# A change to a kernel

A Trainium2 kernel in raw Bass. Each change is traced through the code before it is run; then its result is given, and at the end why.

## The inputs

From the reference program:

~~~python
kernel_name = 'mk_recurrent_d1_jaxref_r4_60df3b'
~~~

The reference program's inputs, by name, type and shape:

~~~text
L0_attn_x: float32 [8, 512, 256]
L0_attn_w_q: float32 [256, 256]
L0_attn_w_k: float32 [256, 256]
L0_attn_w_v: float32 [256, 256]
L0_ffn_wqkv: float32 [2, 256, 1536]
L0_ffn_q_scale: float32 [2, 64]
L0_ffn_k_scale: float32 [2, 64]
L0_ffn_wo: float32 [2, 512, 256]
L0_ffn_ln_g: float32 [2, 256]
L0_ffn_ln_b: float32 [2, 256]
L0_ffn_w1: float32 [2, 256, 1364]
L0_ffn_b1: float32 [2, 1364]
L0_ffn_w2: float32 [2, 682, 256]
L0_ffn_b2: float32 [2, 256]
~~~

## The kernel

This version passes the check below. Parts that the changes do not touch are left out, as marked.

~~~python
import math
from contextlib import ExitStack
import numpy as np
import concourse.bass as bass
from concourse import mybir
ALU = mybir.AluOpType
ACT = mybir.ActivationFunctionType
AX = mybir.AxisListType
F32 = mybir.dt.float32
F32R = mybir.dt.float32r
BF16 = mybir.dt.bfloat16
P = 128
B, N, D = 8, 512, 256
TT = N // P
KD = D // P
HEADS, DH = 8, 64
INNER = HEADS * DH
HID = int(D * 4 * 2 / 3)
HFULL = HID // P
HREM = HID - HFULL * P
HT = HFULL + 1
# ... lines 22 to 30 left out
XW = 2 * (N + 4)
X1 = N + 4
NLE = "natural_log_exp_and_others"
SILU = "silu_and_others"
def ge(engine, sem, value):
    if not isinstance(value, int) or value > 0:
        engine.wait_ge(sem, value)
def at(ap, i):
    return ap[:, bass.ds(i, 1)]
def x_view(xT, b):
    return xT[:, bass.ds(b, 1), 0:2 * X1].rearrange("p b (k c) -> p (b k) c", k=KD)[:, :, 0:N]
def h_view(xT, b):
    return xT[:, bass.ds(b, 1), 0:2 * (X1 - 1)].rearrange("p b (k c) -> p (b k) c", k=KD)[:, :, 0:N]
# ... lines 44 to 47 left out
class Weights:
    def __init__(self, ctx, nc, io):
        def sb(name, shape, dt=F32):
            return ctx.enter_context(nc.sbuf_tensor("w_" + name, shape, dt))
# ... lines 52 to 54 left out
        self.w1_hi = sb("w1_hi", [P, KD, W1T * P], F32R)
# ... lines 56 to 60 left out
        self.w2_hi = sb("w2_hi", [P, HT, D], F32R)
        place = up32(nc.sbuf_base)
        self.w2_lo = sb("w2_lo", [P, HT, D], F32R)
        self.w2_raw = nc.alloc_sbuf_tensor_at("w_w2_raw", [P, HT, D], F32, offset=place)
        self.gcol = sb("g", [P, LAYERS, KD])
        self.bcol = sb("b", [P, LAYERS, KD])
# ... lines 67 to 71 left out
        names = ("wq_in0 wq_in1 w1_in small tabs w1pad w2pad wo_in wo_hi wo_lo w2_in w2_hi w2_lo b1pad wq_hi wq_lo w1_hi w1_lo").split()
        self.S = {n: ctx.enter_context(nc.semaphore("w_" + n)) for n in names}
# ... lines 74 to 76 left out
    def load_w1(self, sp, layer, stage):
        w1 = self.io["w1"][layer].rearrange("(k p) n -> p k n", p=P)
        sp.wait_ge(self.S["w1pad"], layer + 1)
        for s in range(2):
            sp.dma_start(stage[:, :, s * HFULL * P:(s + 1) * HFULL * P], w1[:, :, s * HID:s * HID + HFULL * P]).then_inc(self.S["w1_in"], 16)
            c = 2 * HFULL * P + s * GATE0
            sp.dma_start(stage[:, :, c:c + HREM], w1[:, :, s * HID + HFULL * P:(s + 1) * HID]).then_inc(self.S["w1_in"], 16)
    def load_wo(self, sp, layer):
        sp.dma_start(self.wo_raw[:, :, :], self.io["wo"][layer].rearrange("(k p) n -> p k n", p=P)).then_inc(self.S["wo_in"], 16)
    def load_w2(self, sp, layer):
        sp.dma_start(self.w2_raw[:, 0:HFULL, :], self.io["w2"][layer, 0:HFULL * P].rearrange("(k p) n -> p k n", p=P)).then_inc(self.S["w2_in"], 16)
        for p0 in (0, GATE0):
            sp.dma_start(self.w2_raw[p0:p0 + HREM, HFULL, :], self.io["w2"][layer, HFULL * P:HID]).then_inc(self.S["w2_in"], 16)
    def load_small(self, sp, scl, scls):
# ... lines 91 to 93 left out
        for l in range(LAYERS):
# ... lines 95 to 102 left out
            for dst, n in ((self.gcol, "ln_g"), (self.bcol, "ln_b"), (self.b2col, "b2")):
                sp.dma_start(dst[:, l, :], io[n][l].rearrange("(k p) -> p k", p=P), allow_slow_non_contiguous=True).then_inc(small, 16)
            b1 = io["b1"][l]
            for s in range(2):
                full = b1[s * HID:s * HID + HFULL * P].rearrange("(j p) -> p j", p=P)
                sp.dma_start(self.b1col[:, l, s * HFULL:(s + 1) * HFULL], full, allow_slow_non_contiguous=True).then_inc(small, 16)
                rest = b1[s * HID + HFULL * P:(s + 1) * HID].rearrange("(p j) -> p j", j=1)
                sp.dma_start(self.b1col[s * GATE0:s * GATE0 + HREM, l, 2 * HFULL:W1T], rest, allow_slow_non_contiguous=True).then_inc(small, 16)
# ... lines 111 to 116 left out
    def high_w1(self, act, layer, stage, k):
        act.wait_ge(self.S["w1_in"], 64 * (layer + 1))
        act.activation(self.w1_hi[:, k, :], stage[:, k, :], ACT.Copy).then_inc(self.S["w1_hi"], 1)
    def low_wqkv(self, dve, layer, stage, c):
        dve.wait_ge(self.S["wq_hi"], 3 * layer + c + 1)
        cols = slice(c * INNER, (c + 1) * INNER)
        dve.tensor_tensor(self.wq_lo[:, :, cols], stage[:, :, cols], self.wq_hi[:, :, cols].bitcast(F32), ALU.subtract).then_inc(self.S["wq_lo"], 1)
    def low_w1(self, dve, layer, stage, k):
        dve.wait_ge(self.S["w1_hi"], KD * layer + k + 1)
        dve.tensor_tensor(self.w1_lo[:, k, :], stage[:, k, :], self.w1_hi[:, k, :].bitcast(F32), ALU.subtract).then_inc(self.S["w1_lo"], 1)
# ... lines 127 to 129 left out
    def low_wo(self, dve, layer):
        dve.wait_ge(self.S["wo_hi"], layer + 1)
        dve.tensor_tensor(self.wo_lo[:, :, :], self.wo_raw[:, :, :], self.wo_hi[:, :, :].bitcast(F32), ALU.subtract).then_inc(self.S["wo_lo"], 1)
    def w2_parts(self, layer):
        return ((slice(0, P), slice(0, HT)),) if layer == 0 else ((slice(0, P), slice(0, HFULL)), (slice(0, HREM), slice(HFULL, HT)),
                                                                   (slice(GATE0, GATE0 + HREM), slice(HFULL, HT)))
# ... lines 136 to 140 left out
    def low_w2(self, dve, layer):
        dve.wait_ge(self.S["w2_hi"], layer + 1)
        for r, k in self.w2_parts(layer):
            last = dve.tensor_tensor(self.w2_lo[r, k, :], self.w2_raw[r, k, :], self.w2_hi[r, k, :].bitcast(F32), ALU.subtract)
        last.then_inc(self.S["w2_lo"], 1)
class Shared:
    def __init__(self, ctx, nc):
        def sb(name, shape, dt=F32):
            place = up32(nc.sbuf_base)
            return place, ctx.enter_context(nc.sbuf_tensor("l_" + name, shape, dt))
        def pb(name, n=1):
            return ctx.enter_context(nc.psum_tensor("l_" + name, [P, 512 * n], F32))
        self.att_at, self.att = sb("att", [P, 2, B * TT * D])
        self.ffn_at, self.ffn = sb("ffn", [P, 6, N])
        self.u_hi_at, self.u_hi = sb("u_hi", [P, HT, N], F32R)
        self.u_lo_at, self.u_lo = sb("u_lo", [P, HT, N], F32R)
        self.zero = sb("zero", [P, 1])[1]
        self.ring = [pb("ring0"), pb("ring1")]
        self.psS = pb("psS", 2)
        self.psP = pb("psP", 2)
        self.psF = pb("psF", 2)
# ... lines 162 to 172 left out
def attention_programs(nc, ctx, io, W, C, xT, ident, identb, ones, epsc, first_high, first_low, first_projection,
                       first_squares, first_inverse, first_zeros, first_rotation):
    def small(name, shape, dt=F32):
        return ctx.enter_context(nc.sbuf_tensor(name, shape, dt))
    def sem(name):
        return ctx.enter_context(nc.semaphore("a_" + name))
# ... lines 179 to 199 left out
    back = Places(nc, C.u_hi_at, HT * N * 4)
    Pr = back.sb("a_p", [P, TT, N])
    V = back.sb("a_v", [P, TT, D])
    back = Places(nc, C.u_lo_at, HT * N * 4)
# ... lines 204 to 214 left out
    psS = (C.psS[:, 0:512], C.psS[:, 512:1024])
    psP = (C.psF[:, 0:512], C.psF[:, 512:1024])
    psT, psO = C.psP[:, 0:512], C.psP[:, 512:1024]
    w_bank = (psS[0], psS[1], psT)
    qkT_bank = (psT, psP[0])
    names = ("id_in id_bf consts w_in0 w_in1 w_in2 c_in w_tr w_hi w_lo x_in0 bn agg lnv rstd xn xT_ps xT_hi xT_sb xT_lo "
             "proj_ps t2_done t1_done rot_done qkT_ps qkT_sb s_ps m_bias exp_done "
             "rinv_done pT_ps pT_sb o_ps").split()
    S = {n: sem(n) for n in names}
# ... lines 224 to 240 left out
    def sync(sp):
        sp.dma_start(x_in[:, :, :], x_v[0]).then_inc(S["x_in0"], 16)
        for j, w in enumerate(("wq", "wk", "wv")):
            if j == 0:
                sp.dma_start(ident[:, :], io["ident"]).then_inc(S["id_in"], 16)
# ... lines 246 to 269 left out
    def gpsimd(pool):
        pool.wait_ge(S["c_in"], 48)
        def layer_tables():
            pool.wait_ge(WS["small"], W.SMALL)
            for l in range(LAYERS):
                for tab, s in ((W.cosT, scl), (W.sinT, scls)):
                    rows = tab[:, l].rearrange("p t j d -> p t (j d)")
                    pool.tensor_tensor(rows, rows, s[:, l].rearrange("p j d -> p (j d)").unsqueeze(1).broadcast_to([P, TT, 2 * DH]), ALU.mult).then_inc(WS["tabs"], 1)
        def step(i, front, back):
            if front:
                for t in range(TT):
# ... lines 281 to 285 left out
                    pool.tensor_tensor(dst[:, :, :, 0], src[:, :, :, 1], tab[:, :, :, 0], ALU.mult).then_inc(S["t2_done"], 1)
                    pool.tensor_tensor(dst[:, :, :, 1], src[:, :, :, 0], tab[:, :, :, 1], ALU.mult).then_inc(S["t2_done"], 1)
            if isinstance(i, int) and B - 3 <= i < B:
                pool.wait_ge(S["rot_done"], TT * (i + 1))
            if isinstance(i, int) and i == B - 3:
# ... lines 291 to 293 left out
                pool.memset(stage1[:, :, 2 * HFULL * P:], 0.0).then_inc(WS["w1pad"], 1)
# ... lines 295 to 303 left out
    def scalar(act):
# ... lines 305 to 313 left out
        def norm(i):
            ge(act, S["agg"], i + 1)
            act.activation(lnv[:, :], mv[:, :, 1], ACT.Ln, bias=epsc[:, 0:1]).then_inc(S["lnv"], 1)
            ge(act, S["lnv"], i + 1)
            act.activation(rstd[:, :], lnv[:, :], ACT.Exp, scale=-0.5).then_inc(S["rstd"], 1)
# ... lines 319 to 322 left out
        def copy_x(i):
            ge(act, S["xT_lo"], KD * i + 1)
            act.activation(xT[:, bass.ds(i, 1), X1:X1 + N], ring[1][:, :].unsqueeze(1), ACT.Copy).then_inc(S["xT_sb"], 1)
        def softmax(i, t):
            w = (t + 1) * P
            ge(act, S["m_bias"], TT * (i - 1) + t + 1)
            act.activation(Pr[:, t, 0:w], psS[t % 2][:, 0:w], ACT.Exp, bias=nb[:, t:t + 1],
                           accum_out=sums[:, t:t + 1]).then_inc(S["exp_done"], 1)
        def out(i, t, bank=psO):
# ... lines 332 to 335 left out
            act.activation(O[:, t, :], bank[:, 0:D], ACT.Copy, scale=rinv[:, t:t + 1]).then_inc(S["o_sb"], 1)
# ... lines 337 to 352 left out
        def step(i, front, back):
# ... lines 354 to 390 left out
            if back:
                out(i, 3, psO if front else psS[0])
# ... lines 393 to 405 left out
        for j in range(3):
            act.wait_ge(S["w_tr"], j + 1)
            act.activation(whi[:, :, j * D:(j + 1) * D], w_bank[j][:, :].rearrange("p (k o) -> p k o", k=KD), ACT.Copy,
                           scale=w_scale[j]).then_inc(S["w_hi"], 1)
        pipeline(act, step)
    def vector(dve):
        dve.memset(epsc[:, :], EPS).then_inc(S["consts"], 1)
        dve.memset(ones[:, :], 1.0 / D)
        dve.memset(xT[:, :, X1 - 1], 0.0)
        dve.memset(W.b1col[:, :, :], 0.0).then_inc(WS["b1pad"], 1)
        dve.memset(W.w2_raw[:, HFULL, :], 0.0).then_inc(WS["w2pad"], 1)
# ... lines 417 to 428 left out
        def normal(i):
            ge(dve, S["rstd"], i + 1)
            for t in range(TT):
                last = dve.tensor_scalar(xn[:, t, :], x_in[:, t, :], mv[:, t, 0:1], rstd[:, t:t + 1], ALU.subtract, ALU.mult)
            last.then_inc(S["xn"], 1)
        def low(i):
            ge(dve, S["xT_ps"], i + 1)
            for k in (1, 0):
                ge(dve, S["xT_hi"], KD * i + KD - k)
                dve.tensor_tensor(hlo[:, k, :], ring[k][:, :], hhi[:, k, :].bitcast(F32), ALU.subtract).then_inc(S["xT_lo"], 1)
            dve.tensor_copy(xT[:, bass.ds(i, 1), 0:N], ring[0][:, :].unsqueeze(1)).then_inc(S["xT_sb"], 1)
        def rotate(i, t, between=None):
# ... lines 441 to 443 left out
            dve.tensor_tensor(r, raw[:, t % 2, :].rearrange("p (q d) -> p q d", q=2), tab, ALU.mult).then_inc(S["t1_done"], 1)
# ... lines 445 to 448 left out
            dve.tensor_tensor(rot[:, t, :], rot[:, t, :], t2[:, t % 2, :], ALU.add).then_inc(S["rot_done"], 1)
        def maxima(i, t):
            n = TT * (i - 1) + t + 1
            ge(dve, S["s_ps"], n)
            dve.tensor_reduce(nb[:, t:t + 1], psS[t % 2][:, 0:(t + 1) * P], AX.X, ALU.max, negate=True).then_inc(S["m_bias"], 1)
# ... lines 454 to 456 left out
        def p_copy(i, t):
            w = (t + 1) * P
            ge(dve, S["pT_ps"], TT * (i - 1) + t + 1)
            dve.tensor_copy(PT[:, t, 0:w], psP[t % 2][:, 0:w]).then_inc(S["pT_sb"], 1)
# ... lines 461 to 503 left out
        dve.tensor_copy(identb[:, :], ident[:, :]).then_inc(S["id_bf"], 1)
        for j in range(3):
            dve.wait_ge(S["w_hi"], j + 1)
            part = slice(j * D, (j + 1) * D)
            dve.scalar_tensor_tensor(out=wlo[:, :, part], in0=w_bank[j][:, :].rearrange("p (k o) -> p k o", k=KD), scalar=w_scale[j],
                                     in1=whi[:, :, part].bitcast(F32), op0=ALU.mult, op1=ALU.subtract).then_inc(S["w_lo"], 1)
        dve.wait_ge(S["c_in"], 48)
        pipeline(dve, step)
    def tensor(pe):
        pe.wait_ge(S["id_in"], 16)
        for j in range(3):
            pe.wait_ge(S[f"w_in{j}"], 16)
            for k in range(KD):
                for o in range(KD):
                    last = pe.transpose(w_bank[j][:, k * D + o * P:k * D + (o + 1) * P],
                                        wraw[:, KD * j + o, k * P:(k + 1) * P], ident[:, :])
            last.then_inc(S["w_tr"], 1)
        def x_transposes(i):
            ge(pe, S["xn"], i + 1)
            for k in range(KD):
                ge(pe, S["proj_sb"], TILES * i + k - 1 if not isinstance(i, int) or i else 0)
                for t in range(TT):
                    last = pe.transpose(ring[k][:, t * P:(t + 1) * P], xn[:, t, k * P:(k + 1) * P], ident[:, :])
# ... lines 527 to 544 left out
        def qk_transposes(i, t):
# ... lines 546 to 548 left out
            for a in range(2 * KD):
                last = pe.transpose(qkT_bank[t % 2][:, a * P:(a + 1) * P], rot[:, t, a * P:(a + 1) * P], ident[:, :])
            last.then_inc(S["qkT_ps"], 1)
        def scores(i, t):
# ... lines 553 to 556 left out
            for k in range(KD):
                pe.matmul(psS[t % 2][:, 0:w], QK[:, k, t * P:(t + 1) * P], QK[:, KD + k, 0:w], start=(k == 0), stop=False, skip_group_check=True)
            pe.matmul(psS[t % 2][:, w - P:w], identb[:, :], maskT[:, N - P:N], start=False, stop=True, skip_group_check=True).then_inc(S["s_ps"], 1)
        def p_transposes(i, t):
# ... lines 561 to 563 left out
            for k in range(t + 1):
                last = pe.transpose(psP[t % 2][:, k * P:(k + 1) * P], Pr[:, t, k * P:(k + 1) * P], ident[:, :])
            last.then_inc(S["pT_ps"], 1)
        def values(i, t, bank=psO):
            ge(pe, S["pT_sb"], TT * (i - 1) + t + 1)
            ge(pe, S["proj_sb"], TILES * i)
            if t and bank is psO:
                ge(pe, S["o_sb"], TT * (i - 1) + t)
            for k in range(t + 1):
                last = pe.matmul(bank[:, 0:D], PT[:, t, k * P:(k + 1) * P], V[:, k, :], start=(k == 0), stop=(k == t))
            last.then_inc(S["o_ps"], 1)
        def step(i, front, back):
# ... lines 576 to 608 left out
            if back:
                values(i, 3, psO if front else psS[0])
# ... lines 611 to 621 left out
def layers_programs(nc, ctx, io, W, C, xT, ident, identb, ones, epsc):
    def sb(name, shape, dt=F32):
        return ctx.enter_context(nc.sbuf_tensor("l_" + name, shape, dt))
    def sem(name):
        return ctx.enter_context(nc.semaphore("l_" + name))
    QKW = 2 * INNER
    wq_hi, wq_lo, w1_hi, w1_lo = W.wq_hi, W.wq_lo, W.w1_hi, W.w1_lo
# ... lines 629 to 648 left out
    at_end = nc.alloc_sbuf_tensor_at("l_at_end", [P, 2 * KD, N], F32, offset=place)
    place, ffn_buf = C.ffn_at, C.ffn
    stage1 = ffn_buf[:, :, :].rearrange("p a b -> p (a b)")[:, 0:KD * W1T * P].rearrange("p (k n) -> p k n", k=KD)
    dF, sqF, rstdF = ffn_buf[:, 0:2, :], ffn_buf[:, 2:4, :], ffn_buf[:, 4, :]
    fhi, flo = (nc.alloc_sbuf_tensor_at("l_" + n, [P, KD, N], F32R, offset=place + 4 * a * N) for n, a in (("fhi", 2), ("flo", 4)))
    U_hi, U_lo = C.u_hi, C.u_lo
    between_units = [place[:, c * N:(c + 1) * N] for place in (probs[:, 1], probs[:, 0], rot[:, TT - 1]) for c in range(2)]
    def low_done(u, j):
        return (S["u_lo"], HFULL * u + j + 1) if j < HFULL else (S["u_lo_last"], u + 1)
    def high_done(i, j):
        return (S["u_hi"], HACT * (i - 1) + j + 1) if j < HACT else (S["u_hi_end"], (HT - HACT) * (i - 1) + j - HACT + 1)
    def gate_of(j, attn):
        return between_units[j] if attn else at_end[:, j % 4, :]
    QT = part(1, 2).rearrange("p (b c) -> p b c", b=INNER // P)
    stage = att[:, 1, 3 * QKW:3 * QKW + KD * 3 * INNER].rearrange("p (k n) -> p k n", k=KD)
    KT = part(0, 2).rearrange("p (b c) -> p b c", b=INNER // P)
    V = part(0, 3).rearrange("p (t c) -> p t c", t=TT)
    nb = sb("nb", [P, 3, TT])
    spare = sb("spare", [P, UNITS])
    sums = sb("sums", [P, 3, TT])
    rinv = sb("rinv", [P, 3, TT])
    ring, psS, psP, psF = C.ring, C.psS, C.psP, C.psF
    scores_of = (psS, psF)
    down_of = (ring[1][:, :], psS[:, 0:N])
    proj_of = (ring[0][:, :], ring[1][:, :], psP[:, 0:N], psP[:, N:2 * N])
    hidden_of = ((psF[:, 0:N], psF[:, N:2 * N]), (ring[0][:, :], ring[1][:, :]))
    names = ("zeros h_ready "
# ... lines 676 to 687 stand in the diff
        step(0, 0, None)
        with e.Fori(1, B - 1) as i:
            step(i, 0, 0)
        step(B - 1, 0, 0, True)
        step(B, 1, 0)
        with e.Fori(B + 1, 2 * B) as i:
            step(i, 1, 1)
        step(2 * B, None, 1)
    def chunk(pe, i, t, c, fresh=None):
        m, of = 0, 3 * t + c - 4
        if fresh is not None:
            pe.wait_ge(WS["wq_lo"], 3 * fresh + c + 1)
# ... lines 700 to 713 left out
    def square_of(act, i, t, c):
# ... lines 715 to 717 left out
        act.activation(sq[t % 2][:, c * INNER:(c + 1) * INNER], proj_of[(3 * t + c) % 4], ACT.Square).then_inc(S["sq_done"], 1)
    def inverse_norm(act, i, t):
# ... lines 720 to 723 left out
        act.activation(rn[:, t, :], lnq[:, t, :], ACT.Exp, scale=-0.5).then_inc(S["rn_done"], 1)
# ... lines 725 to 727 left out
    def turn_half(dve, i, t, l, j):
# ... lines 729 to 732 left out
        bank, own = proj_of[(3 * t + j) % 4], slice(j * INNER, (j + 1) * INNER)
        dve.tensor_tensor(heads_of(rot[:, t, own], HEADS), heads_of(bank, HEADS),
                          cosT[:, l, t, j, :].unsqueeze(1).broadcast_to([P, HEADS, DH]), ALU.mult)
        src = bank.rearrange("p (h s d) -> p h s d", h=HEADS, s=2)
        dst = t2[t % 2][:, own].rearrange("p (h s d) -> p h s d", h=HEADS, s=2)
        tab = sinT[:, l, t, j, :].rearrange("p (s d) -> p s d", s=2)
        for s in range(2):
            last = dve.tensor_tensor(dst[:, :, s, :], src[:, :, 1 - s, :], tab[:, s, :].unsqueeze(1).broadcast_to([P, HEADS, DH // 2]), ALU.mult)
        last.then_inc(S["turned"], 1)
    def sum_squares_of(dve, i, t):
        n = TT * i + t
        dve.tensor_reduce(ssq[:, t, 0, :], sq[t % 2].rearrange("p (h d) -> p h d", d=DH), AX.X, ALU.add).then_inc(S["ssq_done"], 1)
        ge(dve, S["ssq_done"], n + 1)
        dve.tensor_reduce(lnq[:, t, :], ssq[:, t].rearrange("p a c -> p c a"), AX.X, ALU.max).then_inc(S["clamped"], 1)
    def turned_of(t, attn_alone):
        return psF if attn_alone and t % 2 else psS
    def first_high(act):
        act.activation(hhi[:, :, :], h_view(xT, 0), ACT.Copy).then_inc(S["h_hi"], 1)
    def first_low(pool):
        ge(pool, S["h_hi"], 1)
        pool.tensor_tensor(hlo[:, :, :], h_view(xT, 0), hhi[:, :, :].bitcast(F32), ALU.subtract).then_inc(S["h_lo"], 1)
# ... lines 754 to 770 left out
    def sync(sp):
# ... lines 772 to 776 left out
        sp.wait_ge(S["w2_ps"], KD * B)
# ... lines 778 to 782 left out
        for b in range(B):
            out = io["out"][b].rearrange("(t p) d -> p t d", p=P)
            ge(sp, S["sum_done"], b + 1)
            if b < B - 1:
                sp.dma_start(out, xs[:, 0, b]).then_inc(S["out_done"], 16)
            else:
                sp.dma_start(out[:, :, 0:P], xs[:, 0, b, :, 0:P]).then_inc(S["out_done"], 16)
                ge(sp, S["sum_done"], B + 1)
                sp.dma_start(out[:, :, P:], xs[:, 0, b, :, P:]).then_inc(S["out_done"], 16)
        sp.wait_ge(S["out_done"], 16 * (B + 1))
    def gpsimd(pool):
        def add(i, t):
            n = TT * i + t + 1
            ge(pool, S["turned"], 2 * n)
            pool.tensor_tensor(rot[:, t, :], rot[:, t, :], t2[t % 2], ALU.add).then_inc(S["added"], 1)
        def scale(i, t):
# ... lines 799 to 802 left out
            pool.tensor_tensor(r, r, along(rn[:, t, :], DH), ALU.mult).then_inc(S["rot_done"], 1)
        def low(b, n):
            ge(pool, S["h_hi"], n)
            pool.tensor_tensor(hlo[:, :, :], h_view(xT, b), hhi[:, :, :].bitcast(F32), ALU.subtract).then_inc(S["h_lo"], 1)
        def u_high(i, j, attn):
            rows = P if j < HFULL else GATE0
            u = gate_of(j, attn)[0:rows, :]
            ge(pool, S["u_done"], HT * (i - 1) + j + 1)
            pool.tensor_tensor(U_hi[0:rows, j, :], u, C.zero[0:rows, :].broadcast_to([rows, N]), ALU.add).then_inc(high_done(i, j)[0], 1)
        def u_low(i, j, attn):
            rows = P if j < HFULL else GATE0
            ge(pool, *high_done(i, j))
            pool.tensor_tensor(U_lo[0:rows, j, :], gate_of(j, attn)[0:rows, :], U_hi[0:rows, j, :].bitcast(F32), ALU.subtract).then_inc(low_done(0, j)[0], 1)
        def step(i, la, lf, last=False):
            attn, ffn = la is not None, lf is not None
            def low_f():
                for k in range(KD):
                    ge(pool, S["affine_done"], KD * (i - 1) + k + 1)
                    last = pool.tensor_tensor(flo[:, k, :], dF[:, k], fhi[:, k, :].bitcast(F32), ALU.subtract)
                last.then_inc(S["f_lo"], 1)
            if attn and not ffn:
                pool.wait_ge(S["zeros"], 1)
                for t in range(TT):
                    add(i, t)
                    scale(i, t)
            if attn and ffn:
                add(i, 0)
                add(i, 1)
                scale(i, 0)
                scale(i, 1)
                low_f()
                add(i, 2)
                add(i, 3)
                scale(i, 2)
                scale(i, 3)
            if attn:
                low((i + 1) % B, i + 2)
            if attn and ffn:
                for j in range(HACT):
                    u_low(i, j, attn)
                for j in range(HACT, HT):
                    u_high(i, j, attn)
                u_low(i, HACT, attn)
            if attn:
                for u in range(UNITS):
                    ge(pool, S["rinv_done"], UNITS * i + u + 1)
                    inv = rinv[:, u % 3, :]
                    if u % 2:
                        pr = Pr[u % 3].rearrange("p (g c) -> p g c", g=4)
                        pool.tensor_tensor(pr, pr, along(inv, 2 * P), ALU.mult).then_inc(S["p_done"], 1)
                    else:
                        pr = Pr[u % 3].rearrange("p (h c) -> p h c", h=2)
                        inv = inv.rearrange("p (h t) -> p h t", h=2)
                        pool.tensor_tensor(pr[:, :, P:2 * P], pr[:, :, P:2 * P], inv[:, :, 0:1].broadcast_to([P, 2, P]), ALU.mult)
                        pool.tensor_tensor(pr[:, :, 2 * P:], pr[:, :, 2 * P:], inv[:, :, 1:2].broadcast_to([P, 2, 2 * P]), ALU.mult).then_inc(S["p_done"], 1)
        pipeline(pool, step)
    def scalar(act):
# ... lines 860 to 865 left out
        def high(b, n):
            ge(act, S["proj_ps"], 3 * TT * (n - 1))
            act.activation(hhi[:, :, :], h_view(xT, b), ACT.Copy).then_inc(S["h_hi"], 1)
# ... lines 869 to 871 left out
        def gelu(i, j, l, attn):
            u = i - 1
            ge(act, S["w1_ps"], HT * u + j + 1)
# ... lines 875 to 877 left out
            if j < HFULL:
                act.activation(gate_of(j, attn), gate, ACT.Gelu, bias=b1col[:, l, HFULL + j:HFULL + j + 1]).then_inc(S["gelu_done"], 1)
            else:
                act.activation(gate_of(j, attn)[0:GATE0, :], gate[GATE0:P, :], ACT.Gelu, bias=b1col[GATE0:P, l, 2 * HFULL:W1T]).then_inc(S["gelu_done"], 1)
        def u_high(i, j, attn):
            rows = P if j < HFULL else GATE0
            ge(act, S["u_done"], HT * (i - 1) + j + 1)
            act.activation(U_hi[0:rows, j, :], gate_of(j, attn)[0:rows, :], ACT.Copy).then_inc(high_done(i, j)[0], 1)
        def p_evac(i, u):
            ge(act, S["pT_ps"], UNITS * i + u + 1)
            if u >= 2:
                ge(act, S["o_ps"], PAIRS * i + u // 2)
            cols = columns_of(u)
            act.activation(PT[:, 0, cols], psP[:, 0:cols.stop - cols.start], ACT.Copy).then_inc(S["pT_sb0"], 1)
# ... lines 892 to 898 stand in the diff
        def softmax(i, u, ffn, blocks=range(4)):
            ge(act, S["pT_ps"], UNITS * i + u - 2)
            if ffn and u == 0:
                ge(act, *low_done(i - 1, 3))
            ps = scores_of[u % 2]
            for g in blocks:
                c0 = P if u % 2 == 0 and g % 2 == 0 else 0
                if g % 2 == 0:
                    ge(act, S["m_bias"], 2 * (UNITS * i + u) + g // 2 + 1)
                last = act.activation(Pr[u % 3][:, g * 2 * P + c0:(g + 1) * 2 * P], ps[:, g * 2 * P + c0:(g + 1) * 2 * P], ACT.Exp,
                                      bias=nb[:, u % 3, g:g + 1], scale=-1.0, accum_out=sums[:, u % 3, g:g + 1])
            if 3 in blocks:
                last.then_inc(S["exp_done"], 1)
        def step(i, la, lf, last=False):
            attn, ffn = la is not None, lf is not None
            turn = attn and ffn and la != lf
            def square():
                ge(act, S["d_done"], i)
                act.activation(sqF[:, :, :], dF, ACT.Square).then_inc(S["sqF_done"], 1)
            def inverse_deviation():
                ge(act, S["var_ps"], i)
                act.activation(rstdF[:, :], psF[:, N:2 * N], ACT.Ln, bias=epsc[:, 0:1]).then_inc(S["lnF_done"], 1)
                ge(act, S["lnF_done"], i)
                act.activation(psF[:, 0:N], rstdF[:, :], ACT.Exp, scale=-0.5).then_inc(S["rstdF_done"], 1)
            def high_f():
                ge(act, S["hn_done"], i)
                for k in range(KD):
                    last = act.activation(fhi[:, k, :], dF[:, k], ACT.Identity, scale=W.gcol[:, lf, k:k + 1], bias=W.bcol[:, lf, k:k + 1])
                last.then_inc(S["f_hi"], 1)
            def affine(k):
# ... lines 929 to 945 stand in the diff
                    if j:
# ... lines 947 to 953 stand in the diff
                evacuate(i, 0)
                square()
            if attn:
                evacuate(i, 1, ffn)
            if attn and ffn:
                inverse_deviation()
            if attn:
                square_of(act, i, 2, 0)
                inverse_norm(act, i, 1)
                square_of(act, i, 2, 1)
            if attn and ffn:
                high_f()
# ... lines 966 to 968 left out
            if attn and ffn:
                affine(0)
# ... lines 971 to 973 left out
            if attn and ffn:
                affine(1)
# ... lines 976 to 979 left out
            for j in range(HT):
                if ffn:
                    gelu(i, j, lf, attn)
# ... lines 983 to 1014 left out
    def vector(dve):
# ... lines 1016 to 1021 left out
        def gated(i, j, l, attn):
            ge(dve, S["gelu_done"], HT * (i - 1) + j + 1)
            gate, value = hidden_of[j % 2]
            u = gate_of(j, attn)
            if j < HFULL:
                dve.scalar_tensor_tensor(out=u, in0=value, scalar=b1col[:, l, j:j + 1], in1=u,
                                         op0=ALU.add, op1=ALU.mult).then_inc(S["u_done"], 1)
            else:
                dve.scalar_tensor_tensor(out=u[0:GATE0, :], in0=gate[0:GATE0, :], scalar=b1col[0:GATE0, l, 2 * HFULL:W1T],
                                         in1=u[0:GATE0, :], op0=ALU.add, op1=ALU.mult).then_inc(S["u_done"], 1)
        def u_low(i, j, attn):
            rows = P if j < HFULL else GATE0
            ge(dve, *high_done(i, j))
            low = U_lo[:, j, :] if j < HFULL else U_hi[GATE0:P, j, :]
            dve.tensor_tensor(low, gate_of(j, attn)[0:rows, :], U_hi[0:rows, j, :].bitcast(F32), ALU.subtract).then_inc(low_done(0, j)[0], 1)
        def add_ffn(i, c, l):
            ge(dve, S["w2_ps"], KD * (i - 1) + c + 1)
            xk = xT[:, bass.ds(i - 1 - B * l, 1), c * X1:c * X1 + N]
            dve.scalar_tensor_tensor(out=xk, in0=down_of[c].unsqueeze(1), scalar=b2col[:, l, c:c + 1], in1=xk,
                                     op0=ALU.add, op1=ALU.add).then_inc(S["x_ffn"], 1)
        def combine(b, few=slice(0, KD)):
            n = b + few.start + 1
            ge(dve, S["silu_done"], KD * b + few.stop)
            ge(dve, xs_in[b], 32)
            g = xT[:, b, 0:2 * X1].rearrange("p (k c) -> p k c", k=KD)[:, few, 0:N].rearrange("p k (t d) -> p k t d", t=TT)
            x, s = (xs[:, j, b].rearrange("p t (k d) -> p k t d", k=KD)[:, few] for j in range(2))
            dve.tensor_tensor(g, g, s, ALU.mult).then_inc(S["prod_done"], 1)
            ge(dve, S["prod_done"], n)
            dve.tensor_tensor(x, g, x, ALU.add).then_inc(S["sum_done"], 1)
        def least_of(i, u, blocks=range(4)):
# ... lines 1052 to 1055 left out
            for g in blocks:
                c0 = P if u % 2 == 0 and g % 2 == 0 else 0
                block = ps[:, g * 2 * P + c0:(g + 1) * 2 * P]
                last = dve.tensor_tensor_reduce(out=block, in0=block, in1=maskT[:, c0:2 * P], scale=1.0, scalar=3e38, op0=ALU.add, op1=ALU.min,
# ... lines 1060 to 1065 left out
        def p_evac(i, u):
# ... lines 1067 to 1070 left out
            dve.tensor_copy(PT[:, 1, cols], psP[:, 512:512 + cols.stop - cols.start]).then_inc(S["pT_sb1"], 1)
        def o_low(i, pair):
            ge(dve, S["o_hi"], PAIRS * i + pair + 1)
            dve.tensor_tensor(OT_lo[:, pair, :], ring[pair % 2][:, :], OT_hi[:, pair, :].bitcast(F32), ALU.subtract).then_inc(S["o_lo"], 1)
# ... lines 1075 to 1077 left out
        def step(i, la, lf, last=False):
            attn, ffn = la is not None, lf is not None
            turn = attn and ffn and la != lf
            def less_mean():
                ge(dve, S["h_ready"], i)
                ge(dve, S["mean_ps"], i)
                for k in range(KD):
                    last = dve.tensor_tensor(dF[:, k], dF[:, k], psF[:, 0:N], ALU.subtract)
                last.then_inc(S["d_done"], 1)
            def sum_squares():
                ge(dve, S["sqF_done"], i)
                dve.tensor_tensor(sqF[:, 0, :], sqF[:, 0, :], sqF[:, 1, :], ALU.add).then_inc(S["sq_sum"], 1)
            def normalize():
                ge(dve, S["rstdF_done"], i)
                ge(dve, S["d_done"], i)
                for k in range(KD):
# ... lines 1094 to 1117 stand in the diff
                combine(7, slice(1, 2))
                return
            if attn and ffn:
                rotate(i, 0, la, less_mean)
                sum_squares()
            if attn:
                rotate(i, 1, la)
            if attn and ffn:
                normalize()
            if attn:
                rotate(i, 2, la)
                rotate(i, 3, la)
            for j in range(HT):
# ... lines 1131 to 1134 left out
                if ffn and (j < HFULL or turn or not attn):
                    gated(i, j, lf, attn)
            if turn:
                ge(dve, S["u_done"], HT * i)
                dve.memset(stage1[:, :, 2 * HFULL * P:], 0.0).then_inc(WS["w1pad"], 1)
            if attn:
                for u in range(UNITS + 3):
# ... lines 1142 to 1145 left out
                    if u == 0 and ffn and not turn:
                        gated(i, HFULL, lf, attn)
# ... lines 1148 to 1151 left out
                    if u == 1 and ffn:
                        u_low(i, HT - 1, attn)
                    if u == 4:
                        least_of(i, u, range(2, 4))
                    if u == 5 and ffn:
                        add_ffn(i, 0, lf)
# ... lines 1158 to 1167 left out
            if ffn:
                add_ffn(i, 1, lf)
# ... lines 1170 to 1179 left out
            if attn:
                ge(dve, S["wo_ps"], i + 1)
                for k in range(KD):
                    xk = xT[:, bass.ds(i - B * la, 1), k * X1:k * X1 + N]
                    dve.tensor_tensor(xk, xk, psF[:, k * N:(k + 1) * N].unsqueeze(1), ALU.add).then_inc(S["x_attn"], 1)
                ge(dve, S["x_attn"], KD * (i + 1))
                h = h_view(xT, i - B * la)
                dve.tensor_tensor(rstdF[:, :].unsqueeze(1), h[:, 0:1, :], h[:, 1:2, :], ALU.add).then_inc(S["h_sum"], 1)
                dve.tensor_scalar(dF, h, 1.0, None, ALU.mult).then_inc(S["h_ready"], 1)
# ... lines 1189 to 1191 left out
    def tensor(pe):
        def project(i, t, fresh=None):
            for c in range(3):
                chunk(pe, i, t, c, fresh)
        def mean(i):
            ge(pe, S["h_sum"], i)
            pe.matmul(psF[:, 0:N], ones[:, :], rstdF[:, :], start=True, stop=True).then_inc(S["mean_ps"], 1)
        def variance(i):
            ge(pe, S["sq_sum"], i)
            pe.matmul(psF[:, N:2 * N], ones[:, :], sqF[:, 0, :], start=True, stop=True).then_inc(S["var_ps"], 1)
        def hidden(i, j, attn, parts=("hi", "lo"), ahead=None):
            u = i - 1
            if j == 1 and attn:
                ge(pe, S["turned"], 2 * TT * (i + 1))
                ge(pe, S["v_sb"], TT * (i + 1))
            if j >= 2:
# ... lines 1208 to 1219 stand in the diff
            if "lo" in parts:
                last.then_inc(S["w1_ps"], 1)
        def down(i, c, tiles, ahead=None):
            for k in tiles:
                if c == 0:
                    ge(pe, *low_done(i - 1, k))
                terms = ((W.w2_hi, U_hi), (W.w2_lo, U_hi)) if k == HFULL else ((W.w2_hi, U_hi), (W.w2_hi, U_lo), (W.w2_lo, U_hi))
                for m, (w, u) in enumerate(terms):
                    if ahead is not None and k == tiles[-1] and m == len(terms) - 1:
                        score_operands(i, ahead)
                    last = pe.matmul(down_of[c], w[:, k, c * P:(c + 1) * P], u[:, k, :], start=(k == 0 and m == 0), stop=(k == HFULL and m == 1))
            if HT - 1 in tiles:
                last.then_inc(S["w2_ps"], 1)
        def transposes(i, t, alone=False):
            n, free_after = TT * i + t, 2 if alone else 1
            for j, (there, free, done) in enumerate((("rot_done", "qT_sb", "qT_ps"), ("rot_done", "kT_sb", "kT_ps"))):
# ... lines 1236 to 1238 left out
                for a in range(INNER // P):
                    last = pe.transpose(turned_of(t, alone)[:, j * 512 + a * P:j * 512 + (a + 1) * P],
                                        rot[:, t, j * INNER + a * P:j * INNER + (a + 1) * P], ident[:, :])
                last.then_inc(S[done], 1)
        def score_operands(i, u, tiles=TT):
            if u < 2:
                ge(pe, S["qT_sb"], TT * i + tiles)
                ge(pe, S["kT_sb"], TT * i + tiles)
# ... lines 1247 to 1263 left out
        def p_transposes(i, u):
# ... lines 1265 to 1268 left out
            for par in range(2):
                for tt in range(2):
                    for own in (range(2) if u % 2 or tt else (1,)):
                        src = par * 512 + tt * 2 * P + own * P
                        dst = par * 512 + (tt * 2 + own - (0 if u % 2 else 1)) * P
                        last = pe.transpose(psP[:, dst:dst + P], Pr[u % 3][:, src:src + P], ident[:, :])
            last.then_inc(S["pT_ps"], 1)
        def values(i, pair, ffn):
            if pair == 1 and ffn:
                ge(pe, S["x_ffn"], KD * (i - 1) + 1)
            ge(pe, S["pT_sb0"], UNITS * i + 2 * pair + 2)
            ge(pe, S["pT_sb1"], UNITS * i + 2 * pair + 2)
            if pair == 0:
                ge(pe, S["v_sb"], TT * (i + 1))
            if pair >= 2:
                ge(pe, S["o_lo"], PAIRS * i + pair - 1)
            for t in range(TT):
                w = 2 * P if t < TT - 1 else P
                for par in range(2):
                    rows, h = slice(par * DH, (par + 1) * DH), 2 * pair + par
                    last = pe.matmul(ring[pair % 2][rows, t * P:t * P + w], V[:, t, h * DH:(h + 1) * DH], PT[:, par, t * 2 * P:t * 2 * P + w],
                                     start=(t == 0), stop=(t == TT - 1), skip_group_check=True)
            last.then_inc(S["o_ps"], 1)
# ... lines 1292 to 1300 stand in the diff
                ge(pe, S["o_lo"], PAIRS * i + a + 1)
                for c in range(KD):
                    for m, (w, o) in enumerate(((W.wo_hi, OT_hi), (W.wo_hi, OT_lo), (W.wo_lo, OT_hi))):
                        last = pe.matmul(psF[:, c * N:(c + 1) * N], w[:, a, c * P:(c + 1) * P], o[:, a, :],
                                         start=(a == 0 and m == 0), stop=(a == PAIRS - 1 and m == 2))
            if PAIRS - 1 in pairs:
                last.then_inc(S["wo_ps"], 1)
        def step(i, la, lf, last=False):
# ... lines 1309 to 1326 stand in the diff
                turned_back(15)
                return
            if attn and ffn:
                project(i, 0, la if turn else None)
            if attn and not ffn:
                pe.wait_ge(C.a_out, TT * B - 1)
            if attn and ffn:
                mean(i)
            if attn:
                project(i, 1)
            if attn and ffn:
                variance(i)
            if attn:
                project(i, 2)
                project(i, 3)
            if ffn:
                pe.wait_ge(WS["w1_lo"], KD * (lf + 1))
            for j in range(HT):
                if ffn and j == 0:
                    hidden(i, j, attn, ("hi",))
                elif ffn:
                    hidden(i, j, attn, ahead=0 if attn and j == HT - 1 else None)
# ... lines 1349 to 1355 left out
                if ffn and j == 0:
                    hidden(i, j, attn, ("lo",))
            if attn and ffn:
                scores(i, 0)
                ge(pe, S["u_done"], HT * (i - 1) + HFULL)
# ... lines 1361 to 1364 left out
            if ffn:
                ge(pe, S["x_attn"], KD * i)
                pe.wait_ge(WS["w2_lo"], lf + 1)
                down(i, 0, range(0, 4), ahead=2 if attn else None)
            if attn:
                for u in range(2, UNITS + 3):
# ... lines 1371 to 1381 left out
                    if ffn and u == 3:
                        down(i, 0, range(5, HT), ahead=4)
# ... lines 1384 to 1388 left out
                    if ffn and u == UNITS + 1:
                        down(i, 1, range(5, HT))
# ... lines 1391 to 1396 left out
def build(nc, io):
    with ExitStack() as ctx:
        xT = ctx.enter_context(nc.sbuf_tensor("xT", [P, B, XW], F32))
        ident = ctx.enter_context(nc.sbuf_tensor("ident", [P, P], F32))
        identb = ctx.enter_context(nc.sbuf_tensor("identb", [P, P], BF16))
        ones = ctx.enter_context(nc.sbuf_tensor("ones", [P, P], F32))
        epsc = ctx.enter_context(nc.sbuf_tensor("eps", [P, 1], F32))
        W = Weights(ctx, nc, io)
        C = Shared(ctx, nc)
        layers, lead = layers_programs(nc, ctx, io, W, C, xT, ident, identb, ones, epsc)
        attention = attention_programs(nc, ctx, io, W, C, xT, ident, identb, ones, epsc, *lead)
# ... lines 1408 to 1428 left out
def shape_constants():
# ... lines 1430 to 1446 left out
    sign = np.concatenate([-np.ones(DH // 2, f), np.ones(DH // 2, f)])
# ... lines 1448 to 1457 left out
    return dict(acos=rows(acos), asin=rows(asin), fcos=rows(fcos), fsin=rows(fsin), amask=amask, fmask=fmask, ident=np.eye(P, dtype=f))
# ... lines 1459 to 1479 left out
~~~

## The check

Each version is built for the chip and then run in the instruction-level simulator with its race detector on. The run must end, and the outputs must be finite and agree with the reference within bounds. A version can fail by a data race, a semaphore race, a deadlock, NaN or inf, wrong values, a read of memory that it has not written, or a refusal by the build. The simulator fills memory that was never written with NaN and refuses most reads of bytes that still belong to an earlier tile. The race detector takes semaphore waits and drains, with what follows from them, as order. Queue order serves between TensorE's matmuls and transposes, except in the row-tile case below; on another engine it does not order a compute instruction's write after an earlier compute instruction's read, whatever the distance. It also counts as data races, when nothing orders them, two engines on one PSUM bank and 32-partition quadrant, reads included; two matmuls from different row tiles of one tiling mode into one bank and quadrant; and two Pool instructions in which different Q7 cores both read or both write the same 16 partitions, the cores being counted from each operand's start partition. A wait on an engine's compute instruction covers its earlier compute instructions. Most reads of SBUF or PSUM bytes last written under another tensor's name are refused, padding included.

## Change 1, to the kernel above

~~~diff
--- before.py
+++ after.py
@@ -676,12 +676,13 @@
              "h_hi h_lo proj_ps v_sb sq_done ssq_done turned added rot_done clamped lnq_done rn_done "
              "qT_ps qT_sb kT_ps kT_sb s_ps m_bias exp_done rinv_done p_done pT_ps "
              "pT_sb0 pT_sb1 o_ps o_hi o_lo wo_ps x_attn h_sum mean_ps d_done sqF_done sq_sum var_ps lnF_done rstdF_done hn_done affine_done "
-             "f_hi f_lo w1_ps gelu_done u_done u_hi u_hi_end u_lo u_lo_last w2_ps x_ffn y_ps silu_done prod_done sum_done out_done").split()
+             "f_hi f_lo w1_ps gelu_done u_done u_hi u_hi_end u_lo u_lo_last w2_ps x_ffn y_ps silu_done prod_done sum_done d_half sq_half hn_half f_half affine_end out_done").split()
     S = {n: sem(n) for n in names}
     WS = W.S
     xs = att[:, :, :].rearrange("p j (b t d) -> p j b t d", b=B, t=TT)
     xs_in = [sem(f"xs_in{b}") for b in range(B)]
-    y_of = (psP[:, N:2 * N], psS[:, N:2 * N])
+    four = (psP[:, N:2 * N], psS[:, N:2 * N], psP[:, 0:N], psS[:, 0:N])
+    y_of = four + four + four[0:2] + four[0:3] + (psF[:, 0:N],) + four[0:2]
     def columns_of(u):
         return slice(384, 896) if u % 2 else slice(0, 384)
     def pipeline(e, step):
@@ -892,7 +893,7 @@
         def silu(n):
             b, c = n // KD, n % KD
             ge(act, S["y_ps"], n + 1)
-            act.activation(xT[:, b, c * X1:c * X1 + N], y_of[n % 2], ACT.Silu).then_inc(S["silu_done"], 1)
+            act.activation(xT[:, b, c * X1:c * X1 + N], y_of[n], ACT.Silu).then_inc(S["silu_done"], 1)
         def o_evac(i, pair):
             ge(act, S["o_ps"], PAIRS * i + pair + 1)
             act.activation(OT_hi[:, pair, :], ring[pair % 2][:, :], ACT.Copy).then_inc(S["o_hi"], 1)
@@ -929,17 +930,19 @@
                 act.activation(dF[:, k], dF[:, k], ACT.Identity, scale=W.gcol[:, lf, k:k + 1], bias=W.bcol[:, lf, k:k + 1]).then_inc(S["affine_done"], 1)
             if not attn:
                 act.preload_act_table_set(SILU)
-                for n in range(9):
+                for n in range(6):
                     silu(n)
-                square()
-                silu(9)
+                for k in range(KD):
+                    ge(act, *(S["d_done"], i) if k else (S["d_half"], 1))
+                    act.activation(sqF[:, k, :], dF[:, k], ACT.Square).then_inc(S["sqF_done" if k else "sq_half"], 1)
                 act.preload_act_table_set(NLE)
                 inverse_deviation()
                 act.preload_act_table_set(SILU)
-                high_f()
                 for k in range(KD):
-                    affine(k)
-                for n in range(10, 14):
+                    ge(act, *(S["hn_done"], i) if k else (S["hn_half"], 1))
+                    act.activation(fhi[:, k, :], dF[:, k], ACT.Identity, scale=W.gcol[:, lf, k:k + 1],
+                                   bias=W.bcol[:, lf, k:k + 1]).then_inc(S["f_hi" if k else "f_half"], 1)
+                for n in range(6, 10):
                     silu(n)
                 for j in range(HT):
                     gelu(i, j, lf, attn)
@@ -947,7 +950,7 @@
                         u_high(i, j - 1, attn)
                 u_high(i, HT - 1, attn)
                 act.preload_act_table_set(SILU)
-                for n in range(14, 2 * B):
+                for n in range(10, 2 * B):
                     silu(n)
                 return
             if attn and ffn:
@@ -1094,24 +1097,34 @@
                     last = dve.tensor_tensor(dF[:, k], dF[:, k], psF[:, 0:N], ALU.mult)
                 last.then_inc(S["hn_done"], 1)
             if not attn:
-                less_mean()
+                ge(dve, S["h_ready"], i)
+                ge(dve, S["mean_ps"], i)
+                for k in range(KD):
+                    dve.tensor_tensor(dF[:, k], dF[:, k], psF[:, 0:N], ALU.subtract).then_inc(S["d_done" if k else "d_half"], 1)
                 combine(0)
-                sum_squares()
+                ge(dve, S["rstdF_done"], i)
+                for k in range(KD):
+                    ge(dve, *(S["d_done"], i) if k else (S["d_half"], 1))
+                    dve.tensor_tensor(dF[:, k], dF[:, k], psF[:, 0:N], ALU.mult).then_inc(S["hn_done" if k else "hn_half"], 1)
+                full = at_end[:, KD:2 * KD, :]
+                for k in range(KD):
+                    ge(dve, *(S["hn_done"], i) if k else (S["hn_half"], 1))
+                    last = dve.tensor_scalar(full[:, k], dF[:, k], W.gcol[:, lf, k:k + 1], W.bcol[:, lf, k:k + 1], ALU.mult, ALU.add)
+                last.then_inc(S["affine_end"], 1)
+                dve.wait_ge(S["affine_end"], 1)
+                ge(dve, S["f_hi"], i)
+                dve.tensor_tensor(flo[:, :, :], full, fhi[:, :, :].bitcast(F32), ALU.subtract).then_inc(S["f_lo"], 1)
                 combine(1)
-                normalize()
-                ge(dve, S["affine_done"], KD * i)
-                dve.tensor_tensor(flo[:, :, :], dF, fhi[:, :, :].bitcast(F32), ALU.subtract).then_inc(S["f_lo"], 1)
+                gated(i, 0, lf, attn)
                 combine(2)
-                combine(3)
-                gated(i, 0, lf, attn)
-                combine(4)
                 for j in range(1, HT):
                     gated(i, j, lf, attn)
                     u_low(i, j - 1, attn)
-                    if j == 3:
-                        combine(5)
+                    if j in (2, 3):
+                        combine(j + 1)
                 u_low(i, HT - 1, attn)
                 add_ffn(i, 0, lf)
+                combine(5)
                 combine(6)
                 combine(7, slice(0, 1))
                 add_ffn(i, 1, lf)
@@ -1208,12 +1221,18 @@
                 ge(pe, S["u_done"], HT * u + j - 1)
             terms = [(k, w, fhi) for k in range(KD) for w in (w1_hi, w1_lo)] + [(k, w1_hi, flo) for k in range(KD)]
             tiles = ((HFULL + j, 0), (j, 1)) if j < HFULL else ((2 * HFULL, 0),)
+            halves = not attn and j == 0
             for wanted in parts:
-                ge(pe, S["f_lo" if wanted == "lo" else "f_hi"], i)
-                for tile, bank in tiles:
+                if wanted == "hi" and halves:
+                    pe.wait_ge(S["f_half"], 1)
+                else:
+                    ge(pe, S["f_lo" if wanted == "lo" else "f_hi"], i)
+                for tile, bank in reversed(tiles) if halves else tiles:
                     for n, (k, w, a) in enumerate(terms):
                         if ahead is not None and n == 3 * KD - 1:
                             score_operands(i, ahead)
+                        if halves and wanted == "hi" and k == 1 and w is w1_hi:
+                            ge(pe, S["f_hi"], i)
                         if (a is flo) == (wanted == "lo"):
                             last = pe.matmul(hidden_of[j % 2][bank], w[:, k, tile * P:(tile + 1) * P], a[:, k, :],
                                              start=(n == 0), stop=(n == 3 * KD - 1))
@@ -1292,9 +1311,9 @@
         def turned_back(n):
             b, c = n // KD, n % KD
             ge(pe, S["x_ffn"], KD * (B + b) + (c + 1 if b == B - 1 else KD))
-            ge(pe, S["silu_done"], n - 1)
+            ge(pe, S["silu_done"], n - 3 if n < 10 else min(n - 2, 10) if n < 14 else n - 3)
             for t in range(TT):
-                last = pe.transpose(y_of[n % 2][:, t * P:(t + 1) * P], xT[:, b, c * X1 + t * P:c * X1 + (t + 1) * P], ident[:, :])
+                last = pe.transpose(y_of[n][:, t * P:(t + 1) * P], xT[:, b, c * X1 + t * P:c * X1 + (t + 1) * P], ident[:, :])
             last.then_inc(S["y_ps"], 1)
         def output(i, pairs):
             for a in pairs:
@@ -1309,18 +1328,28 @@
             attn, ffn = la is not None, lf is not None
             turn = attn and ffn and la != lf
             if not attn:
-                for n in range(4):
+                for n in range(2):
                     turned_back(n)
-                mean(i)
-                for n in range(4, 10):
+                for k in range(KD):
+                    ge(pe, S["x_attn"], KD * (i - 1) + k + 1)
+                    last = pe.matmul(psF[:, 0:N], ones[:, :], xT[:, B - 1, k * (X1 - 1):k * (X1 - 1) + N], start=(k == 0), stop=(k == KD - 1))
+                last.then_inc(S["mean_ps"], 1)
+                for n in range(2, 6):
                     turned_back(n)
-                variance(i)
-                for n in range(10, 14):
+                for k in range(KD):
+                    ge(pe, *(S["sqF_done"], i) if k else (S["sq_half"], 1))
+                    last = pe.matmul(psF[:, N:2 * N], ones[:, :], sqF[:, k, :], start=(k == 0), stop=(k == KD - 1))
+                last.then_inc(S["var_ps"], 1)
+                for n in range(6, 10):
                     turned_back(n)
                 for j in range(HT):
                     hidden(i, j, attn)
-                ge(pe, S["x_attn"], KD * i)
+                    if j == 3:
+                        for n in range(10, 13):
+                            turned_back(n)
                 down(i, 0, range(HT))
+                ge(pe, S["u_done"], HT * (i - 1) + HFULL)
+                turned_back(13)
                 down(i, 1, range(0, 3))
                 turned_back(14)
                 down(i, 1, range(3, HT))
~~~

### Trace

1. The hunks in order.
 - Names: adds semaphores d_half, sq_half, hn_half, f_half, affine_end. y_of becomes a tuple indexed by n over psP, psS and psF.
 - silu: reads y_of[n].
 - ACT last step: silus split 6/4/6. Squares and fhi go per k, and affine is dropped.
 - DVE last step: subtract and multiply per k, with new writes to at_end slots 2 and 3 (`full`). sum_squares is gone and the combines move.
 - PE hidden: for the last step's j=0, tiles are reversed and f_half is waited first.
 - turned_back: new silu_done waits.
 - PE step: mean is taken directly from xT, variance from two sqF halves. Transposes are regrouped and the x_attn wait before down moves into the mean.

2. Constants: HID=682, HFULL=5, HREM=42, HT=6, KD=2, B=8, and the last step has i=16. y_of has 4+4+2+3+1+2 = 16 entries. Banks for n=0..15: P1 S1 P0 S0, P1 S1 P0 S0, P1 S1, P1 S1 P0, F0, P1 S1.

3. Are the bank reuses covered? For n<10 the wait is n-3: n=4 waits 1 (silu 0 read P1), n=7 waits 4 (silu 3 read S0), n=9 waits 6 (silu 5). Each matches the reader at n-4. n=14 waits 11, so silu 10 is done; n=15 waits 12, so silu 11 is done.

4. n=10 waits min(8,10)=8, which covers silus 0..7 only, yet P1 was last read by silu 8, needing 9. Is this a collision? turned_back(10) is issued after hidden(3), which ran `ge(pe, S["u_done"], HT * u + j - 1)`, value 92, so gated(1) is complete. gated(1) waited gelu_done 92, and ACT issues gelu(1) after silu 6..9. A wait on an engine's compute instruction covers its earlier compute instructions, so silu 8 and silu 9 are ordered.

5. n=13 writes psF[:,0:N]. Its last users are hidden(4) and gelu(4). `ge(pe, S["u_done"], HT * (i - 1) + HFULL)` is 95, so gated(4) is complete and gelu(4) before it. hidden(5) uses only ring[0]. Ordered.

6. First use of P0 and S0 (n=2,3). P0 was read by ACT p_evac, and values waited pT_sb0. S0 is down_of[1], read by add_ffn(15,1) on DVE. turned_back(2) follows the mean, which waited x_attn 32, incremented by DVE after that add_ffn. The softmax reads of psS precede the p_transposes, as exp feeds rinv and p_done. down(16,1) writes S0 after silu 7, complete by step 4's chain.

7. Mean: `xT[:, B - 1, k * (X1 - 1):...+N]`. h_view cuts 2*(X1-1) columns into rows of 515, so its k=1 starts at 515, the zeroed column X1-1. The slices agree: 0..511 and 515..1026. Step 15 raises x_attn to 31 and 32, and the waits are 31 and 32. psF0 was last read by the k=0 residual add, covered by 31. The k=1 add reads psF1, another bank. ones holds 1/D, so the sum is the same mean. The instructions are fp32 matmuls with start at k=0 and stop at k=1, and mean_ps rises once, to 16.

8. The h_sum wait is gone; does rstdF stay ordered? DVE writes it at h_sum, then ACT Ln overwrites after var_ps, which needs d_half, a later DVE instruction. Ordered.

9. Variance: ACT square k=0 waits d_half, k=1 waits d_done 16. PE waits sq_half and sqF_done 16. The call `*(..) if k else (..)` unpacks the chosen pair. psF1 was last read by the k=1 residual add, covered by x_attn 32. ACT then waits var_ps, so Exp into psF0 follows both DVE subtractions, through d_done and sqF_done.

10. Multiply: DVE waits rstdF_done 16, so both ACT squares have read dF. The k waits give read-after-write on dF. ACT fhi k=0 waits hn_half and overwrites sqF slot 2, whose PE read ended by var_ps. fhi k=1 is the same in slot 3.

11. PE hidden(0) starts on f_half while DVE may still multiply k=1 from psF0. The tiles are ((5,0),(0,1)), reversed, so bank psF1 comes first. Its last reader was Ln, earlier on ACT than f_half. Terms n=0,1 are k=0; at n=2 (`k == 1 and w is w1_hi`) f_hi 16 is waited, which needs hn_done. Only then comes bank psF0. The start at n=0 and stop at n=5 per bank are intact, and the lo pass waits f_lo. w1_ps sits on the final matmul, after both banks.

12. `full` in at_end[2:4] is written before any gate use. Could the bytes be live? Line 649's place is left out. If it overlaps rot, probs or gates of step 15, all those reads precede wo_ps 16, which DVE awaited: PE consumed p_done, rot_done and all low_done values before its last output matmuls. All of att is the xs view, and gates already lived in at_end while xs was awaited by combines 5 to 7, but the place cannot be confirmed. Afterwards gelu(2) overwrites slot 2 only once w1_ps reaches 93, past hidden(0) lo, which waited f_lo. The subtraction that read `full` increments f_lo, so this is closed.

13. flo occupies slots 4,5. rstdF in slot 4 was read by Exp before rstdF_done. fhi is complete by f_hi, and `full` by affine_end (DVE, second instruction, covering the first). The tensor_scalar takes [P,1] fp32 SBUF scalars, legal. Two roundings against ACT's fused one differ by about an fp32 ulp.

14. Dropped producers: affine_done and sq_sum are unused in the last step by the printed waits. Pool's printed code does nothing in it. f_lo's 16th increment comes from DVE, after the 15th was awaited by PE.

15. Deadlock trace. PE: tb 0,1, mean (needs DVE step 15), tb 2..5 (silu up to 2), variance. ACT: silu 0..5, squares, Ln, Exp, fhi, silu 6..9 (y_ps 10, before hidden). DVE: subtract, combine 0 (silu 2), multiply, full, flo, combine 1 (4), gated 0, combine 2 (6), combines 3 and 4 (8, 10), all before or beside gelus. Tail: down(0), tb 13, down(1) part, tb 14 needs silu 10, which needs only ACT's u_high(5) and y_ps 11. add_ffn 0 gives x_ffn 31 for tb 14. combine 5 needs 12, combine 6 needs 14 (tb 13), combine 7 first half needs 15 (tb 14), add_ffn 1 needs w2_ps 32, then tb 15. No cycle. x_ffn for n=12,13 is 30, already reached.

16. ring1 for down(0): gated(3) is covered by hidden(5)'s u_done 94. Tables: Square already ran under the SILU preload, Ln and Exp under NLE, Identity under SILU.

17. Weighing: no printed access is left open. The riskiest is P1 at n=10, whose own count is one short; hidden(3)'s u_done wait closes it. What remains is the unseen place of at_end. The forecast is a pass.

Verdict before the run: it passes the check (chance of passing: 85 in 100).

### Result

The version passed the check. It also gave the right result on a Trainium2 chip.

## Why change 1 passed

A near version failed with a data race:

~~~text
PsumBankConflict: PSUM bank conflict (core 0): PE WRITE(l_psF) and the earlier DVE READ(l_psF) both use PSUM bank 6, partitions 0-31, and nothing orders them: the earlier instruction is DVE instruction #2638 and engine PE is only synchronized with DVE instructions through #2637.
Prior Instruction I-4003 : DVE TensorTensor wait:S[l_d_done]>=16 out=[dt.float32@l_ffn_set+512:[[3072, 128], [1, 512]]] in=[dt.float32@l_ffn_set+512:[[3072, 128], [1, 512]], dt.float32@l_psF_set:[[1024, 128], [1, 512]]] op=AluOpType.mult  update:S[l_hn_done]++1
[cut]
~~~

From that version to this one:

~~~diff
--- before.py
+++ after.py
@@ -1228,5 +1228,5 @@
                 else:
                     ge(pe, S["f_lo" if wanted == "lo" else "f_hi"], i)
-                for tile, bank in tiles:
+                for tile, bank in reversed(tiles) if halves else tiles:
                     for n, (k, w, a) in enumerate(terms):
                         if ahead is not None and n == 3 * KD - 1:
~~~

The delicate place is the early start of `hidden` for the last step's `j == 0`. PE waits only `f_half`. ACT raises that after the k=0 `fhi`, which needs `hn_half`, so DVE's k=1 multiply may still be reading `psF[:, 0:N]`.

`tiles` is `((5,0),(0,1))`, and `hidden_of[0]` is the two halves of psF. `for tile, bank in reversed(tiles) if halves else tiles:` sends the first matmuls into `psF[:, N:2 * N]`. Its last reader, the Ln, precedes the k=0 `fhi` on ACT. In that bank the first k=1 `w1_hi` term waits `f_hi`, hence `hn_done`, before bank 0 is written.

The near version used plain `tiles` and wrote bank 0 first. Its message shows this: a PE write to l_psF in bank 6 against DVE #2638, the multiply that updates `l_hn_done`, with PE synchronized only through #2637 (likely the k=0 multiply). Bank 6 is `psF[:, 0:N]` by counting the `Shared` allocations.

The deciding rule is in the message, the check and the PSUM skill page: two engines on one bank and quadrant must be ordered, reads included.

The trace in hindsight. The forecast was right. Step 11 decided it: it named the possible overlap with DVE's k=1 multiply, the reversed order, and the `f_hi` wait before bank psF0. The near version's message confirms that hazard.

Recounted: n=10 waits 8 where silu 8 needs 9, closed by `u_done` 92; n=13 is closed by `u_done` 95; `combine(7, slice(0, 1))` needs 15.

Step 17 ranked the P1 reuse as riskiest; step 4 closes it soundly, but the near failure lay at step 11. Step 12 rested on the left-out place of `at_end`. The pass settles that doubt for the checker, and the chip run gave the right result.

To carry over. When a combined wait is split so that matmuls start after the first half, check which PSUM bank they write first against the other engine's still-running second half, and find the wait that precedes the first write to the bank it reads.
